# A change to a kernel

A Trainium2 kernel in raw Bass. Each change is traced through the code before it is run; then its result is given, and at the end why.

## The inputs

The reference program's inputs, by name, type and shape:

~~~text
L0_attn_a_x: float32 [16, 512, 128]
L0_attn_a_Wqk: float32 [128, 256]
L0_attn_a_bqk: float32 [256]
L0_attn_a_Wv: float32 [128, 128]
L0_attn_a_bv: float32 [128]
L0_attn_a_Wn: float32 [128, 16]
L0_attn_a_bn: float32 [16]
L0_attn_a_Wo: float32 [128, 128]
L0_attn_a_bo: float32 [128]
L0_attn_b_wq: float32 [128, 128]
L0_attn_b_bq: float32 [128]
L0_attn_b_wk: float32 [128, 128]
L0_attn_b_bk: float32 [128]
L0_attn_b_wv: float32 [128, 128]
L0_attn_b_bv: float32 [128]
L0_attn_b_wo: float32 [128, 128]
L0_attn_b_bo: float32 [128]
L0_ffn_router_w: float32 [128, 16]
L0_ffn_gate_w: float32 [16, 128, 128]
L0_ffn_up_w: float32 [16, 128, 128]
L0_ffn_down_w: float32 [16, 128, 128]
~~~

## The kernel

This version passes the check below. Parts that the changes do not touch are left out, as marked.

~~~python
from contextlib import ExitStack
import concourse.bass as bass
from concourse import mybir
F32 = mybir.dt.float32
BF16 = mybir.dt.bfloat16
I32 = mybir.dt.int32
U32 = mybir.dt.uint32
ALU = mybir.AluOpType
ACT = mybir.ActivationFunctionType
AX = mybir.AxisListType
P = 128
D = 128
H = 16
DH = D // H
GH = 4
NG = H // GH
E = 16
K = 2
B = 16
SEQ = 512
TB = SEQ // P
T = B * SEQ
NT = T // P
CAP = -(-T * K * 5 // (E * 4))
UT = 2
UR = UT * P
SPAN = K * CAP + UR
UNITS = 80
GU = 2
GT = GU * UT
GROUPS = UNITS // GU
NX = 4
assert UNITS >= T * K // UR + E - 1 and GROUPS % NX == 0
DUMMY = E * SPAN
UNSENT = DUMMY + UR
ZROW = UNITS * UR
TOPU = 6
# ... lines 38 to 43 stand in the diff
EPS = 1e-5
SCALE = float(DH) ** -0.5
CALLS = B + 3
LNMAX = -(-K * CAP // UR)
def build(nc, w, out):
    ctx = ExitStack()
    with ctx:
        def sb(name, shape, dt=F32):
            return ctx.enter_context(nc.sbuf_tensor(name, shape, dt))
        def pb(name):
            return ctx.enter_context(nc.psum_tensor(name, [P, 512], F32))
        def sem(name):
            return ctx.enter_context(nc.semaphore(name))
        disp = nc.dram_tensor("disp", [DUMMY + UR, D], F32).ap()
        ybuf = nc.dram_tensor("ybuf", [ZROW + P, D], F32).ap()
        qparts = [nc.dram_tensor(f"qparts{h}", [3, P, SEQ], BF16).ap() for h in range(2)]
        kparts = [nc.dram_tensor(f"kparts{h}", [3, P, SEQ], BF16).ap() for h in range(2)]
        xs = sb("xs", [P, NT, D])
        sent = sb("sent", [P, NT * K])
        expt = sb("expt", [P, NT * K])
        slots = sb("slots", [P, NT * K], I32)
        wts = sb("wts", [P, NT * K])
        gu_w = sb("gu_w", [P, E, 2 * D])
        dn_w = sb("dn_w", [P, E, D])
        rt_w = sb("rt_w", [P, E])
        a_wq = sb("a_wq", [P, D])
        a_wk = sb("a_wk", [P, D])
        a_wkv = sb("a_wkv", [P, 2 * D])
        a_wn = sb("a_wn", [P, E])
        a_wnr = sb("a_wnr", [P, D])
        a_wo = sb("a_wo", [P, D])
        b_wq = sb("b_wq", [P, D])
        b_wk = sb("b_wk", [P, D])
        b_wqv = sb("b_wqv", [P, 2 * D])
        b_wo = sb("b_wo", [P, D])
        cols = sb("cols", [P, 6])
        a_kvb = sb("a_kvb", [P, 2 * D])
        b_qvb = sb("b_qvb", [P, 2 * D])
        a_bo = sb("a_bo", [P, D])
        b_bo = sb("b_bo", [P, D])
        ident = sb("ident", [P, P])
        ones = sb("ones", [P, P])
        zeros = sb("zeros", [P, UT * D])
        onesb = sb("onesb", [P, P], BF16)
        before = sb("before", [P, P], BF16)
        causal = sb("causal", [P, P])
        block8 = sb("block8", [P, P])
# ... lines 91 to 214 left out
        bank = [pb(f"bank{i}") for i in range(2)] + [pair[i // 2][:, i % 2, :] for i in range(2 * RING)]
        names = ("w_in w_in2 stacks_zero vm_zero consts0 consts1 consts2 consts3 ms0 ms1 wnr x_in0 x_in1 bias_added " + " ".join(f"{k}_{n}" for k in ("att", "ffn") for n in "xn_ready tp_done xT_ready".split()) + " stats moments rs rstd_ready "
                 ""
                 "x1_ready logits_done lmax_done lsub_done lexp_done lsum_done linv_done top_done topi_done topf_done oneh_done "
                 "rank_done rkoh_done rk_done ohnew_done ohsum_done keep_done sbase_done soff_done sval_done sgo_done slots_ready "
# ... lines 220 to 233 left out
        def settle(eng):
            eng.sem_inc(s["settled"], 1)
        AHEAD = 16
        def each_batch(eng, body):
# ... lines 238 to 242 left out
            body(B - 2, B // 2 - 1, 0, fetch=False)
            body(B - 1, B // 2 - 1, 1, next=False, fetch=False)
        @block.sync
        def _(sp):
            for h in range(2):
                sp.sem_inc(s[f"y_out{h}"], AHEAD)
# ... lines 249 to 261 left out
            def stacks(n, i, h):
# ... lines 263 to 266 left out
                for m, (cq, ck) in enumerate(PRODUCTS):
                    rows = slice(m * DH, (m + 1) * DH)
                    for stack, parts, c in ((stackq, qparts, cq), (stackk, kparts, ck)):
                        sp.dma_start(stack[h][rows, :, :], parts[h][c].rearrange("(d h) t -> d h t", h=H)).then_inc(
# ... lines 271 to 297 left out
            def experts(layer):
# ... lines 299 to 333 left out
                sp.sem_inc(s["stored_all"], 1)
# ... lines 335 to 344 left out
        def _(pool):
            pool.sem_inc(s["xnf_free"], 2)
# ... lines 347 to 387 left out
            def send(g, i, h):
# ... lines 389 to 397 left out
                pool.sem_inc(s["xnf_free"], 1)
            def fetch(g, h):
                pool.wait_ge(s["slg_ready"], g + 1)
                settle(pool)
                for j in range(TB * K):
                    pool.indirect_dma_start(
                        out=yg[h][:, j, :], out_offset=None, in_=ybuf,
                        in_offset=bass.IndirectOffsetOnAxis(ap=slg[h][:, j:j + 1], axis=0),
                    ).then_inc(s[f"got{h}"], 16)
            def fetched(i, h):
                pool.wait_ge(s[f"got{h}"], (i + 1) * 16 * TB * K)
                pool.sem_inc(s["fetched"], 1)
            def add_bias(b, g, row):
                pool.wait_ge(s["att_xn_ready"], g + 1)
                settle(pool)
                xb = xs[:, tiles_of(b), :]
                pool.tensor_tensor(xb, xb, row[:, :].unsqueeze(1).to_broadcast([P, TB, D]), ALU.add).then_inc(s["bias_added"], 1)
            pool.wait_ge(s["w_in"], 16 * 13)
            def rests(n, k, q):
                pool.wait_ge(s["first_parts"], n + 1)
                settle(pool)
                pool.tensor_tensor(restq[:, :], qTs[q][:, :], part[0][:, 0, :], ALU.subtract)
                pool.tensor_tensor(restk[:, :], kTs[k][:, :], part[1][:, 0, :], ALU.subtract).then_inc(s["rest_ready"], 1)
                pool.wait_ge(s["second_parts"], n + 1)
                settle(pool)
                pool.tensor_tensor(part[0][:, 2, :], restq[:, :], part[0][:, 1, :], ALU.subtract)
                pool.tensor_tensor(part[1][:, 2, :], restk[:, :], part[1][:, 1, :], ALU.subtract).then_inc(s["third_parts"], 1)
            def masked_v(b, h, c, first=False):
                pool.wait_ge(s["tok_ready"], 2 * b + 2)
                if not first:
                    pool.wait_ge(s["pv_done"], (b - 1) * UA + GH * (c + 1))
                settle(pool)
                dst = vm[:, c, :].rearrange("p (j x) -> p j x", x=VSTEP)[:, :, 0:D].rearrange(
                    "p j (g y) -> p j g y", y=GH * DH)[:, :, :, 0:DH]
                src = toks[h][:, c, D:2 * D].rearrange("p (g j d) -> p j g d", g=NG, j=GH)
                pool.tensor_copy(dst, src).then_inc(s["vm_ready"], 1)
            def attention_a(b, u, h, last=True, next=True, fetch=True):
                if last:
                    add_bias(b - 1, b - 1, a_bo)
                if next:
                    rests(b + 1, 0, 1 - h)
                    for c in range(TB - 1):
                        masked_v(b + 1, 1 - h, c)
                if last:
                    send(b - 1, u + h - 1, 1 - h)
                if next:
                    masked_v(b + 1, 1 - h, TB - 1)
            rests(0, 0, 0)
            pool.wait_ge(s["vm_zero"], 1)
            for c in range(TB):
                masked_v(0, 0, c, True)
            each_batch(pool, attention_a)
            add_bias(B - 1, B - 1, a_bo)
            send(B - 1, B // 2 - 1, 1)
# ... lines 452 to 461 stand in the diff
                settle(pool)
                pool.tensor_scalar(sel[:, :], tokrow[:, :], idc[:, 0:1], None, ALU.is_equal).then_inc(s["selrow_done"], 1)
            def body(b, u, h, last=True, next=True, fetch_=True):
                if last:
                    add_bias(b - 1, b - 1 + B, b_bo)
                if fetch_:
                    fetch(b + 2, h)
                if last:
                    selected_rows(b - 1)
                if next:
                    rests(b + 1 + B, 1 - h, 0)
                if fetch_:
                    fetched(u + 1, h)
                if last:
                    send(b - 1 + B, u + h - 1 + B // 2, 1 - h)
            rests(B, 0, 0)
            each_batch(pool, lambda b, u, h, last=True, next=True, fetch=True: body(b, u, h, last, next, fetch))
            add_bias(B - 1, 2 * B - 1, b_bo)
            selected_rows(B - 1)
            send(2 * B - 1, B - 1, 1)
            pool.wait_ge(s["stored_all"], 2)
            fetch(B, 0)
            with pool.Fori(0, B // 2 - 1) as i:
                for h in range(2):
                    fetch(2 * i + h + 1 + B, 1 - h)
                    fetched(i + B // 2, h)
            fetch(2 * B - 1, 1)
            for h in range(2):
                fetched(B - 1, h)
        @block.scalar
        def _(act):
            act.sem_inc(s["hidT_ready"], 1)
            act.wait_ge(s["w_in"], 16 * 13)
            act.activation(a_wnr[:, :].rearrange("p (d h) -> p d h", h=H),
                           a_wn[:, :].unsqueeze(1).to_broadcast([P, DH, H]), ACT.Copy).then_inc(s["wnr"], 1)
            act.activation(cols[:, 2:3], cols[:, 5:6], ACT.Copy, scale=-1.0).then_inc(s["wnr"], 1)
            act.wait_ge(s["wnr"], 2)
            def turned(n, kind, dst, src=bank[0]):
                act.wait_ge(s[kind + "_tp_done"], n + 1)
                act.activation(dst[:, :], src[:, :], ACT.Copy).then_inc(s[kind + "_xT_ready"], 1)
            def apply_norm(b, n, dst, kind, q, call):
                act.wait_ge(s["rstd_ready"], call + 1)
                if kind == "ffn":
                    act.wait_ge(s["xnf_free"], n + 1)
                for j in range(TB):
                    at = q * TB + j
                    last = act.activation(dst[:, j, :], xs[:, b * TB + j, :], ACT.Identity, bias=nmr[:, at:at + 1],
# ... lines 509 to 528 left out
            def context_a(b):
                act.wait_ge(s["pv_done"], b * UA + UA)
                act.activation(ctxT[:, :], bank[1][:, :], ACT.Copy).then_inc(s["ctxT_ready"], 1)
            def attention_a(b, u, h, last=True, next=True, fetch=True):
# ... lines 533 to 536 left out
                if fetch:
# ... lines 538 to 560 left out
                def hT(g, h):
                    act.wait_ge(s["hid_tp"], g + 1 + base)
                    act.activation(hidT[h][:, :, :].rearrange("p j d -> p (j d)"), bank[1][:, :], ACT.Copy).then_inc(s["hidT_ready"], 1)
                xT(0, 0)
                silu(0, 0)
                xT(1, 1)
                silu(1, 1)
                xT(2, 0)
                hT(0, 0)
                with act.Fori(1, GROUPS // 2 - 1) as i:
                    for h in range(2):
                        silu(2 * i + h, h)
                        xT(2 * i + h + 1, 1 - h)
                        hT(2 * i + h - 1, 1 - h)
                silu(GROUPS - 2, 0)
                xT(GROUPS - 1, 1)
                hT(GROUPS - 3, 1)
                silu(GROUPS - 1, 1)
                hT(GROUPS - 2, 0)
                hT(GROUPS - 1, 1)
            experts(0)
            act.wait_ge(s["w_in2"], 16 * 13)
            def first_parts(n, k):
                act.wait_ge(s["bproj_done"], 2 * n + 1)
                act.activation(qT[:, :], bank[0][:, :], ACT.Identity, bias=cols[:, 3:4])
                act.activation(part[0][:, 0, :], bank[0][:, :], ACT.Identity, bias=cols[:, 3:4]).then_inc(s["q_parts"], 1)
                act.wait_ge(s["bproj_done"], 2 * n + 2)
                act.activation(kTs[k][:, :], bank[0][:, :], ACT.Identity, bias=cols[:, 4:5])
                act.activation(part[1][:, 0, :], bank[0][:, :], ACT.Identity, bias=cols[:, 4:5]).then_inc(s["first_parts"], 1)
            def selected_exp(b):
                act.wait_ge(s["aneg_done"], b + 1)
                act.activation(aexp[:, :], bank[1][:, :], ACT.Exp, bias=aneg[:, 0:1], scale=SCALE,
                               accum_out=asum[:, 0:1]).then_inc(s["aexp_done"], 1)
            def largest(b):
                act.wait_ge(s["mT_done"], b + 1)
                act.activation(mT[:, :], bank[0][0:H, :], ACT.Copy, scale=SCALE).then_inc(s["mTs_done"], 1)
            def turned_exp(b):
                act.wait_ge(s["aeT_done"], b + 1)
                act.activation(aexpT[:, :], bank[1][:, :], ACT.Copy).then_inc(s["aeT_ready"], 1)
            def finish(b):
                turned(b + B, "ffn", xfT)
                route_exp(b + B)
            def body(b, u, h, last=True, next=True, fetch=True):
                if last:
                    largest(b - 1)
                if next:
                    turned(b + 1 + B, "att", xnT)
# ... lines 608 to 617 stand in the diff
                if last:
                    finish(b - 1)
            apply_norm(0, B, xna, "att", 0, CALLS)
            turned(B, "att", xnT)
            first_parts(0, 0)
            second_parts(B)
            apply_norm(1, B + 1, xna, "att", 0, CALLS + 1)
            each_batch(act, body)
            largest(B - 1)
            selected_exp(B - 1)
            turned_exp(B - 1)
            apply_norm(B - 1, 2 * B - 1, xnf[1], "ffn", 0, B + 2 + CALLS)
            finish(B - 1)
            experts(1)
# ... lines 632 to 637 stand in the diff
            dve.wait_ge(s["consts2"], 1)
            dve.tensor_reduce(headof[:, :], headpos[:, :, :], AX.X, ALU.add)
            dve.tensor_reduce(inhead[:, :], block8[:, :].rearrange("p (g j d) -> p j g d", g=NG, j=GH)[:, :, :, 0],
                              AX.X, ALU.add).then_inc(s["consts3"], 1)
            def row_stats(call, batches):
                settle(dve)
                for q, b in enumerate(batches):
                    for j in range(TB):
                        last = dve.bn_stats(st[:, q * TB + j, :], xs[:, b * TB + j, :])
                last.then_inc(s["stats"], 1)
            def row_moments(call, W):
                dve.wait_ge(s["stats"], call + 1)
                settle(dve)
                for j in range(W):
                    last = dve.bn_aggr(mv[:, j, :], st[:, j, :])
                last.then_inc(s["moments"], 1)
                dve.wait_ge(s["moments"], call + 1)
                dve.tensor_scalar(lnv[:, 0:W], mv[:, 0:W, 1], EPS, None, ALU.add).then_inc(s["rs"], 1)
                dve.tensor_scalar(lnh[:, 0:W], mv[:, 0:W, 1], EPS, -0.5, ALU.add, ALU.mult)
                dve.wait_ge(s["rs"], call * 11 + 1)
                dve.tensor_scalar(lny[0][:, 0:W].bitcast(I32), lnv[:, 0:W].bitcast(I32), -0.5, float(0x5f3759df),
                                  ALU.mult, ALU.add).then_inc(s["rs"], 1)
            def newton(call, W, steps):
                for r in steps:
                    y, z = lny[r % 2], (lny[1 - r % 2] if r < 2 else rstd)
                    dve.wait_ge(s["rs"], call * 11 + 2 + 3 * r)
                    dve.tensor_tensor(lnt[:, 0:W], y[:, 0:W], y[:, 0:W], ALU.mult).then_inc(s["rs"], 1)
                    dve.wait_ge(s["rs"], call * 11 + 3 + 3 * r)
                    dve.tensor_tensor(lnu[:, 0:W], lnt[:, 0:W], lnh[:, 0:W], ALU.mult).then_inc(s["rs"], 1)
                    dve.wait_ge(s["rs"], call * 11 + 4 + 3 * r)
                    dve.scalar_tensor_tensor(out=z[:, 0:W], in0=lnu[:, 0:W], scalar=1.5, in1=y[:, 0:W],
                                             op0=ALU.add, op1=ALU.mult).then_inc(s["rs"], 1)
            def row_shift(call, W):
                dve.wait_ge(s["rs"], call * 11 + 11)
                dve.scalar_tensor_tensor(out=nmr[:, 0:W], in0=mv[:, 0:W, 0], scalar=-1.0, in1=rstd[:, 0:W],
                                         op0=ALU.mult, op1=ALU.mult).then_inc(s["rstd_ready"], 1)
            def norm(call, *batches, parts=range(5)):
                W = len(batches) * TB
                if 0 in parts:
                    row_stats(call, batches)
                if 1 in parts:
                    row_moments(call, W)
                if 2 in parts:
                    newton(call, W, (0,))
                if 3 in parts:
                    newton(call, W, (1,))
                if 4 in parts:
                    newton(call, W, (2,))
                    row_shift(call, W)
            def route_max(g, at):
                lg = at[:, 0:TB * E].rearrange("p (t e) -> p t e", e=E)
                dve.wait_ge(s["logits_done"], g + 1)
                dve.tensor_reduce(lmax[:, :], lg, AX.X, ALU.max).then_inc(s["lmax_done"], 1)
                dve.wait_ge(s["lmax_done"], g + 1)
                dve.tensor_tensor(lsub[:, :, :], lg, lmax[:, :].unsqueeze(2).to_broadcast([P, TB, E]),
                                  ALU.subtract).then_inc(s["lsub_done"], 1)
            def route_top(g):
                dve.wait_ge(s["lexp_done"], g + 1)
                settle(dve)
                for j in range(TB):
                    last = dve.max(top8[:, j, :], lexp[:, j, :])
                last.then_inc(s["top_done"], 1)
                dve.tensor_reduce(lsum[:, :], lexp[:, :, :], AX.X, ALU.add).then_inc(s["lsum_done"], 1)
                dve.wait_ge(s["top_done"], g + 1)
                settle(dve)
                for j in range(TB):
                    last = dve.max_index(top8i[:, j, :], top8[:, j, :], lexp[:, j, :])
                last.then_inc(s["topi_done"], 1)
                dve.wait_ge(s["lsum_done"], g + 1)
                dve.reciprocal(linv[:, :], lsum[:, :]).then_inc(s["linv_done"], 1)
                dve.wait_ge(s["topi_done"], g + 1)
                dve.tensor_copy(topf[:, :, :], top8i[:, :, 0:K]).then_inc(s["topf_done"], 1)
                dve.wait_ge(s["linv_done"], g + 1)
                dve.tensor_tensor(topw[:, :, :], top8[:, :, 0:K], linv[:, :].unsqueeze(2).to_broadcast([P, TB, K]), ALU.mult)
                dve.wait_ge(s["topf_done"], g + 1)
                for k in range(K):
                    last = dve.tensor_tensor(oneh[:, :, k, :], eiota[:, :].unsqueeze(1).to_broadcast([P, TB, E]),
                                             topf[:, :, k:k + 1].to_broadcast([P, TB, E]), ALU.is_equal)
                last.then_inc(s["oneh_done"], 1)
                dve.wait_ge(s["oneh_done"], g + 1)
                dve.tensor_reduce(ohnew[:, :], oneh[:, :, :, :].rearrange("p t k e -> p (k e) t"), AX.X,
                                  ALU.add).then_inc(s["ohnew_done"], 1)
                dve.tensor_scalar(sbase[:, :, :], topf[:, :, :], float(SPAN), None, ALU.mult).then_inc(s["sbase_done"], 1)
            def route_rows(b, g, h, at):
                dve.wait_ge(s["rank_done"], g + 1)
                dve.tensor_tensor(rkoh[:, :, :], at[:, P:2 * P].rearrange("p (t e) -> p t e", e=E),
                                  oneh[:, :, :, :].rearrange("p t k e -> p (t k) e"), ALU.mult).then_inc(s["rkoh_done"], 1)
                dve.wait_ge(s["ohnew_done"], g + 1)
# ... lines 726 to 732 stand in the diff
                dve.wait_ge(s["soff_done"], g + 1)
                dve.scalar_tensor_tensor(out=sval[:, :, :], in0=sbase[:, :, :], scalar=float(-UNSENT), in1=soff[:, :, :],
                                         op0=ALU.add, op1=ALU.add).then_inc(s["sval_done"], 1)
                dve.tensor_tensor(wts[:, bass.ds(b * TB * K, TB * K)].rearrange("p (t k) -> p t k", k=K),
                                  topw[:, :, :], keep[:, :, :], ALU.mult)
                dve.wait_ge(s["sval_done"], g + 1)
                dve.tensor_tensor(sgo[:, :, :], sval[:, :, :], kbase[:, :, :], ALU.add).then_inc(s["sgo_done"], 1)
                dve.wait_ge(s["sgo_done"], g + 1)
                dve.tensor_tensor(soff[:, :, :], sgo[:, :, :], keep[:, :, :], ALU.mult).then_inc(s["keep_done"], 1)
                dve.wait_ge(s["keep_done"], g + 1)
                dve.tensor_scalar(sli[h][:, :].rearrange("p (t k) -> p t k", k=K), soff[:, :, :], float(UNSENT), None,
                                  ALU.add).then_inc(s["slots_ready"], 1)
                dve.tensor_copy(expt[:, bass.ds(b * TB * K, TB * K)].rearrange("p (t k) -> p t k", k=K), topf[:, :, :])
                dve.tensor_scalar(sent[:, bass.ds(b * TB * K, TB * K)].rearrange("p (t k) -> p t k", k=K),
                                  soff[:, :, :], float(UNSENT), None, ALU.add).then_inc(s["w_ready"], 1)
            dve.wait_ge(s["w_in"], 16 * 13)
            def scaled_q(b, h):
                dve.wait_ge(s["einv_ready"], b + 1)
                dve.wait_ge(s["q_done"], b + 1)
                dve.scalar_tensor_tensor(out=qTs[h][:, :], in0=bank[0][:, :], scalar=cols[:, 0:1], in1=einv[:, :],
                                         op0=ALU.add, op1=ALU.mult).then_inc(s["qT_ready"], 1)
            def k_and_v(b, h, half):
                dve.wait_ge(s["kv_done"], 2 * b + half + 1)
                dve.tensor_tensor(toks[h][:, 2 * half:2 * half + 2, :], bank[3][:, :].rearrange("p (t n) -> p t n", t=2),
                                  a_kvb[:, :].unsqueeze(1).to_broadcast([P, 2, 2 * D]), ALU.add).then_inc(s["tok_ready"], 1)
            def masked_scores(b, n, first):
                if not (first and n < 4):
                    dve.wait_ge(s["pv_done"], b * UA + n - 3)
                dve.wait_ge(s["sc_done"], b * UA + n + 1)
                dve.tensor_tensor(pT[n % 4][:, :, :], bank[4 + n % 4].rearrange("p (j t) -> p j t", j=GH),
                                  causal[:, :].unsqueeze(1).to_broadcast([P, GH, P]), ALU.mult).then_inc(s["pT_ready"], 1)
            def masked_state(b, c):
                dve.wait_ge(s["state_done"], b * (TB - 1) + c + 1)
                dve.tensor_tensor(stm[c % 2][:, :].rearrange("p (h d) -> p h d", h=H),
                                  bank[2][:, 0:D].rearrange("p (h d) -> p h d", h=H),
                                  headof[:, :].unsqueeze(2).to_broadcast([P, H, DH]), ALU.mult).then_inc(s["stm_ready"], 1)
            def residual_a(b):
                dve.wait_ge(s["bias_added"], b + 1)
                dve.wait_ge(s["o_done"], b + 1)
                xb = xs[:, tiles_of(b), :]
                dve.tensor_tensor(xb, xb, bank[0][:, :].rearrange("p (t d) -> p t d", t=TB), ALU.add).then_inc(s["x1_ready"], 1)
                dve.wait_ge(s["x1_ready"], b + 1)
            def attention_a(b, u, h, last=True, next=True, fetch=True):
                for n in range(UA):
                    masked_scores(b, n, not last)
                    if n % NG == 2 and n // NG < TB - 1:
                        masked_state(b, n // NG)
                    if next and n == 2:
                        scaled_q(b + 1, 1 - h)
                    if last and n == 4:
# ... lines 783 to 800 stand in the diff
            scaled_q(0, 0)
            for half in range(2):
                k_and_v(0, 0, half)
            dve.wait_ge(s["x_in1"], 16)
            norm(1, 1)
            each_batch(dve, attention_a)
            b = B - 1
            residual_a(b)
            norm(B + 2, b)
            route_max(b, bank[0])
            route_top(b)
            route_rows(b, b, 1, bank[0])
            def tables(layer):
                n = [layer * 17]
                def link(ins):
                    n[0] += 1
                    ins.then_inc(s["tb"], 1)
                    dve.wait_ge(s["tb"], n[0])
                def wide(t):
                    return t[:, :]
                tc = unitcol[:, 0:1].to_broadcast([P, E])
                dve.wait_ge(s["counts_done"], layer + 1)
                link(dve.tensor_scalar(cnt[:, :, :], bank[1][:, 0:K * E].rearrange("p (k e) -> p k e", k=K),
                                       float(CAP), None, ALU.min))
                dve.tensor_tensor(tailf[:, :], ebase[:, :], cnt[:, 1, :], ALU.add)
                link(dve.tensor_tensor(ntok[:, :], cnt[:, 0, :], cnt[:, 1, :], ALU.add))
                link(dve.tensor_tensor(over[:, :, :], ntok[:, :].unsqueeze(2).to_broadcast([P, E, LNMAX]),
                                       mstep[:, :].unsqueeze(1).to_broadcast([P, E, LNMAX]), ALU.is_gt))
                link(dve.tensor_reduce(ntile[:, :], over[:, :, :], AX.X, ALU.add))
                link(dve.tensor_tensor_scan(tend[:, :], ones[:, 0:E], ntile[:, :], 0.0, ALU.mult, ALU.add))
                link(dve.tensor_tensor(tstart[:, :], tend[:, :], ntile[:, :], ALU.subtract))
                dve.tensor_tensor(past[:, :], tc, wide(tend), ALU.is_ge)
                dve.tensor_tensor(reached[:, :], tc, wide(tstart), ALU.is_ge)
                link(dve.scalar_tensor_tensor(out=rowof[:, :], in0=tstart[:, :], scalar=float(-UR), in1=ebase[:, :],
                                              op0=ALU.mult, op1=ALU.add))
                dve.tensor_tensor(here[:, :], reached[:, :], past[:, :], ALU.subtract)
                dve.tensor_reduce(texp[:, :], past[:, :], AX.X, ALU.add)
                link(dve.tensor_tensor(rowof[:, :], rowof[:, :], cnt[:, 0, :], ALU.subtract))
                dve.tensor_reduce(hsum[:, :], here[:, :], AX.X, ALU.add)
                dve.tensor_scalar(texpc[:, :], texp[:, :], float(E - 1), None, ALU.min)
                dve.tensor_scalar(tlin[:, :], unitcol[:, :], float(UR), float(-DUMMY), ALU.mult, ALU.add)
                link(dve.tensor_tensor(toff[:, :], here[:, :], wide(rowof), ALU.mult))
                dve.tensor_reduce(toffs[:, :], toff[:, :], AX.X, ALU.add)
                link(dve.tensor_tensor(tlin2[:, :], tlin[:, :], hsum[:, :], ALU.mult))
                link(dve.scalar_tensor_tensor(out=trow[:, :], in0=tlin2[:, :], scalar=float(DUMMY), in1=toffs[:, :],
                                              op0=ALU.add, op1=ALU.add))
                dve.tensor_copy(tails[0:1, :], tailf[0:1, :]).then_inc(s["tables"], 1)
# ... lines 848 to 952 left out
            def body(b, u, h, last=True, next=True, fetch=True):
                for n in range(PAIRS):
                    largest(b, h, n)
                    if fetch and n == 0:
# ... lines 957 to 971 left out
                    if fetch and n == 18:
# ... lines 973 to 975 left out
                    if fetch and n == 19:
# ... lines 977 to 979 left out
                    if fetch and n == 20:
                        dve.wait_ge(s["combined"], b + 3)
                    if 20 <= n < 24:
                        norm(b + 2 + CALLS, *([b - 1] if last else []), *([b + 2] if fetch else []),
                             parts=((0,), (1,), (2,), (3, 4))[n - 20])
# ... lines 985 to 994 left out
            norm(CALLS, 0)
# ... lines 996 to 1000 left out
            norm(CALLS + 1, 1)
# ... lines 1002 to 1005 left out
            selected_q(b)
            selected_max(b)
            context(b)
            context_out(b)
            residual(b)
            norm(B + 2 + CALLS, b)
            route_max(b + B, bank[1])
            route_top(b + B)
            route_rows(b, b + B, 1, bank[1])
            tables(1)
            experts(1)
            dve.wait_ge(s["w_ready"], 2 * B)
            indices(0, 0)
            with dve.Fori(0, B // 2 - 1) as i:
                for h in range(2):
                    indices(2 * i + h + 1, 1 - h)
                    add_first(2 * i + h, h, 2 * i + h + B)
                    add_second(2 * i + h, h, 2 * i + h + B)
            indices(B - 1, 1)
            for h in range(2):
                add_first(B - 2 + h, h, 2 * B - 2 + h)
                add_second(B - 2 + h, h, 2 * B - 2 + h)
        @block.tensor
        def _(pe):
            def turn(n, kind, src, dst=bank[0]):
                pe.wait_ge(s[kind + "_xn_ready"], n + 1)
                for j in range(TB):
                    last = pe.transpose(dst[:, j * P:(j + 1) * P], src[:, j, :], ident[:, :])
                last.then_inc(s[kind + "_tp_done"], 1)
            def logits(g, lg):
                pe.wait_ge(s["ffn_xT_ready"], g + 1)
                for j in range(TB):
                    last = pe.matmul(lg[:, j * E:(j + 1) * E], xfT[:, j * P:(j + 1) * P], rt_w[:, :], start=True, stop=True)
                last.then_inc(s["logits_done"], 1)
            def ranks(g, lg):
                pe.wait_ge(s["oneh_done"], g + 1)
                KE = K * E
                rk = lg[:, P:2 * P]
                pe.matmul(rk.rearrange("p (t n) -> p t n", n=KE), onesb[:, :],
                          ohsum[:, :].unsqueeze(1).to_broadcast([P, TB, KE]), start=True, stop=False)
                for j in range(TB - 1):
                    pe.matmul(lg[:, P + (j + 1) * KE:2 * P].rearrange("p (t n) -> p t n", n=KE), onesb[:, :],
                              oneh[:, j, :, :].rearrange("p k e -> p (k e)").unsqueeze(1).to_broadcast([P, TB - 1 - j, KE]),
                              start=False, stop=False)
                pe.matmul(rk, before[:, :], oneh[:, :, :, :].rearrange("p t k e -> p (t k e)"), start=False,
                          stop=True).then_inc(s["rank_done"], 1)
            pe.wait_ge(s["consts3"], 1)
# ... lines 1053 to 1061 stand in the diff
                pe.matmul(bank[3][:, :], a_wk[:, :], xnT[:, :], start=True, stop=True).then_inc(s["k_done"], 1)
            def project_kv(b, half):
                if half:
                    pe.wait_ge(s["tok_ready"], 2 * b + 1)
                else:
                    pe.wait_ge(s["kT_ready"], b + 1)
                for j in range(2):
                    t = 2 * half + j
                    last = pe.matmul(bank[3][:, j * 2 * D:(j + 1) * 2 * D], xnT[:, t * P:(t + 1) * P], a_wkv[:, :],
                                     start=True, stop=True)
                last.then_inc(s["kv_done"], 1)
            def scores_a(b, h, n, first):
                c, g = n // NG, n % NG
                if not (first and n < 4):
                    pe.wait_ge(s["pT_ready"], b * UA + n - 3)
                for j in range(GH):
                    last = pe.matmul(bank[4 + n % 4][:, j * P:(j + 1) * P], stackk[h][:, GH * g + j, c * P:(c + 1) * P],
                                     stackq[h][:, GH * g + j, c * P:(c + 1) * P], start=True, stop=True)
                last.then_inc(s["sc_done"], 1)
            def state(b, h, c):
                if c:
                    pe.wait_ge(s["stm_ready"], b * (TB - 1) + c)
                else:
                    pe.wait_ge(s["tok_ready"], 2 * b + 2)
                pe.matmul(bank[2][:, 0:D], toks[h][:, c, 0:D], toks[h][:, c, D:2 * D], start=(c == 0), stop=True,
                          skip_group_check=True).then_inc(s["state_done"], 1)
            def values(b, h, n):
                c, g = n // NG, n % NG
                if g == 0 and c:
                    pe.wait_ge(s["stm_ready"], b * (TB - 1) + c)
                    pe.matmul(bank[1][:, c * P:(c + 1) * P], stm[(c - 1) % 2][:, :], qTs[h][:, c * P:(c + 1) * P],
                              start=True, stop=False, skip_group_check=True)
                pe.wait_ge(s["pT_ready"], b * UA + n + 1)
                pe.wait_ge(s["vm_ready"], b * TB + c + 1)
                for j in range(GH):
                    last = pe.matmul(bank[1][32 * g:32 * g + 32, c * P:(c + 1) * P],
                                     vm[:, c, j * P + 32 * g:j * P + 32 * g + 32], pT[n % 4][:, j, :],
                                     start=(c == 0 and j == 0), stop=(j == GH - 1), skip_group_check=True)
# ... lines 1100 to 1105 stand in the diff
            def attention_a(b, u, h, last=True, next=True, fetch=True):
                pe.wait_ge(s[f"stack_in{h}"], (u + 1) * 32 * len(PRODUCTS))
                for n in range(UA):
                    scores_a(b, h, n, not last)
# ... lines 1110 to 1122 stand in the diff
                        if next:
                            pe.wait_ge(s["qT_ready"], b + 2)
                        out_a(b - 1)
                    if next and n == 5:
# ... lines 1127 to 1142 stand in the diff
            each_batch(pe, attention_a)
            b = B - 1
            out_a(b)
            turn(b, "ffn", xnf[1])
            logits(b, bank[0])
            ranks(b, bank[0])
            def tables(layer):
                pe.wait_ge(s["ohsum_done"], B * (layer + 1))
                pe.matmul(bank[1][:, 0:K * E], onesb[:, :], ohsum[:, :], start=True, stop=True).then_inc(s["counts_done"], 1)
                pe.wait_ge(s["tb"], 17 * layer + 11)
                for n, src in enumerate((trow, texpc)):
                    last = pe.matmul(bank[1][0:1, n * UNITS:(n + 1) * UNITS], src[:, 0:1], ident[:, 0:UNITS], start=True, stop=True)
                last.then_inc(s["table_done"], 1)
            def experts(layer):
                base = layer * GROUPS
                pe.wait_ge(s["tables"], 2 * (layer + 1))
                pe.wait_ge(s["w_in2"], 16 * 13)
                def turn_x(g, r, i):
                    pe.wait_ge(s[f"xe_in{r}"], (i + 1 + layer * (GROUPS // NX)) * 16 * GU)
                    for j in range(GT):
                        last = pe.transpose(bank[0][:, j * P:(j + 1) * P], xe[r][:, j, :], ident[:, :])
                    last.then_inc(s["xe_tp"], 1)
                def experts_of(g):
                    return [pe.value_load(table[0:1, bass.ds(g * GU + u + UNITS, 1)], min_val=0, max_val=E - 1) for u in range(GU)]
                def gate_up(g, h, ex):
                    pe.wait_ge(s["xeT_ready"], g + 1 + base)
                    for j in range(GT):
                        last = pe.matmul(bank[3 + 2 * h + j // 2][:, j % 2 * 2 * D:(j % 2 + 1) * 2 * D], xeT[h][:, j, :],
                                         gu_w[:, bass.ds(ex[j // UT], 1), :].rearrange("p a n -> p (a n)"), start=True, stop=True)
                    last.then_inc(s["gu_done"], 1)
                def turn_h(g, h):
                    pe.wait_ge(s["hid_done"], g + 1 + base)
                    pe.wait_ge(s["hidT_ready"], g + base + 1)
                    for j in range(GT):
                        last = pe.transpose(bank[1][:, j * P:(j + 1) * P], hid[h][:, j, :], ident[:, :])
                    last.then_inc(s["hid_tp"], 1)
                def down(g, h, ex):
                    pe.wait_ge(s["hidT_ready"], g + 2 + base)
                    pe.wait_ge(s["y_ready"], g + base + 1)
                    for j in range(GT):
                        last = pe.matmul(bank[7][:, j * D:(j + 1) * D], hidT[h][:, j, :],
                                         dn_w[:, bass.ds(ex[j // UT], 1), :].rearrange("p a n -> p (a n)"), start=True, stop=True)
                    last.then_inc(s["y_done"], 1)
                def stage(g, r, i, known, edge=None):
                    h = r % 2
                    ex = experts_of(g)
                    if edge is None or edge >= 2:
# ... lines 1190 to 1230 left out
            def scores(b, h, n, first):
# ... lines 1232 to 1234 left out
                elif not first:
# ... lines 1236 to 1278 left out
            def body(b, u, h, last=True, next=True, fetch=True):
# ... lines 1280 to 1365 left out
~~~

## The check

Each version is built for the chip and then run in the instruction-level simulator with its race detector on. The run must end, and the outputs must be finite and agree with the reference within bounds. A version can fail by a data race, a semaphore race, a deadlock, NaN or inf, wrong values, a read of memory that it has not written, or a refusal by the build. The simulator fills memory that was never written with NaN and refuses most reads of bytes that still belong to an earlier tile.

## Change 1, to the kernel above

~~~diff
--- before.py
+++ after.py
@@ -38,6 +38,7 @@
 PRODUCTS = ((0, 0), (0, 1), (0, 2), (1, 0), (1, 1), (1, 2), (2, 0), (2, 1))
 STACK = DH * len(PRODUCTS)
 UA = TB * NG
+LAG = 3
 RING = 3
 PAIRS = TB * H // 2
 SLOTU = 8
@@ -452,10 +453,10 @@
             pool.wait_ge(s["w_in2"], 16 * 13)
             pool.wait_ge(s["stored_all"], 1)
             fetch(0, 0)
+            fetch(1, 1)
             fetched(0, 0)
             pool.memset(stackk[1][STACK:P, :, :], 0.0)
             pool.memset(stackq[1][STACK:P, :, :], 0.0).then_inc(s["zeroed_q"], 1)
-            fetch(1, 1)
             fetched(0, 1)
             def selected_rows(b):
                 pool.wait_ge(s["idc_done"], b + 1)
@@ -608,10 +609,10 @@
                     first_parts(b + 1, 1 - h)
                 if last:
                     selected_exp(b - 1)
+                    turned_exp(b - 1)
                 if next:
                     second_parts(b + 1 + B)
                 if last:
-                    turned_exp(b - 1)
                     apply_norm(b - 1, b - 1 + B, xnf[1 - h], "ffn", 0, b + 2 + CALLS)
                 if fetch:
                     apply_norm(b + 2, b + 2 + B, xna, "att", int(last), b + 2 + CALLS)
@@ -632,6 +633,7 @@
         @block.vector
         def _(dve):
             dve.sem_inc(s["y_ready"], 1)
+            dve.sem_inc(s["rk_done"], 1)
             for t in (*stackq, *stackk):
                 last = dve.memset(t[STACK:P, :, :], 0.0)
             last.then_inc(s["stacks_zero"], 1)
@@ -726,7 +728,7 @@
                 dve.tensor_tensor(ohsum[:, :], ohsum[:, :], ohnew[:, :], ALU.add).then_inc(s["ohsum_done"], 1)
                 dve.wait_ge(s["rkoh_done"], g + 1)
                 dve.tensor_reduce(rank[:, :, :].rearrange("p t k -> p (t k)"), rkoh[:, :, :], AX.X, ALU.add).then_inc(s["rk_done"], 1)
-                dve.wait_ge(s["rk_done"], g + 1)
+                dve.wait_ge(s["rk_done"], g + 2)
                 dve.tensor_scalar(keep[:, :, :], rank[:, :, :], float(CAP), None, ALU.is_lt)
                 dve.tensor_tensor(soff[:, :, :], rank[:, :, :], ksign[:, :, :], ALU.mult).then_inc(s["soff_done"], 1)
                 dve.wait_ge(s["sbase_done"], g + 1)
@@ -783,18 +785,17 @@
                         residual_a(b - 1)
                     if fetch and n == 4:
                         dve.wait_ge(s[f"x_in{h}"], 16 * (u + 2))
-                    if 4 <= n < 8:
-                        norm(b + 2, *([b - 1] if last else []), *([b + 2] if fetch else []),
-                             parts=((0,), (1,), (2,), (3, 4))[n - 4])
+                    if 4 <= n < 9:
+                        norm(b + 2, *([b - 1] if last else []), *([b + 2] if fetch else []), parts=(n - 4,))
                     if next and n == 6:
                         k_and_v(b + 1, 1 - h, 0)
                     if next and n == 10:
                         k_and_v(b + 1, 1 - h, 1)
-                    if last and n == 11:
+                    if last and n == 12:
                         route_max(b - 1, bank[0])
-                    if last and n == 12:
+                    if last and n == 13:
                         route_top(b - 1)
-                    if last and n == 14:
+                    if last and n == 15:
                         route_rows(b - 1, b - 1, 1 - h, bank[0])
             dve.wait_ge(s["x_in0"], 16)
             norm(0, 0)
@@ -1053,9 +1054,11 @@
             pe.wait_ge(s["wnr"], 1)
             pe.wait_ge(s["w_in"], 16 * 13)
             pe.wait_ge(s["stacks_zero"], 1)
-            def project_nq(b):
+            def project_nq(b, first=False):
                 pe.wait_ge(s["att_xT_ready"], b + 1)
                 pe.matmul(bank[3][:, :], a_wnr[:, :], xnT[:, :], start=True, stop=True).then_inc(s["n_done"], 1)
+                if not first:
+                    pe.wait_ge(s["rk_done"], b - 1)
                 pe.matmul(bank[0][:, :], a_wq[:, :], xnT[:, :], start=True, stop=True).then_inc(s["q_done"], 1)
             def project_k(b):
                 pe.wait_ge(s["einv_ready"], b + 1)
@@ -1100,6 +1103,7 @@
                 last.then_inc(s["pv_done"], 1)
             def out_a(b):
                 pe.wait_ge(s["ctxT_ready"], b + 1)
+                pe.wait_ge(s["rk_done"], b + 1)
                 for j in range(TB):
                     last = pe.matmul(bank[0][:, j * D:(j + 1) * D], ctxT[:, j * P:(j + 1) * P], a_wo[:, :], start=True, stop=True)
                 last.then_inc(s["o_done"], 1)
@@ -1110,13 +1114,13 @@
                     if next and n == 0:
                         turn(b + 1, "att", xna, bank[3])
                     if next and n == 1:
-                        project_nq(b + 1)
+                        project_nq(b + 1, not last)
                     if next and n == 2:
                         project_k(b + 1)
-                    if n == 2 and last:
+                    if n == LAG and last:
                         pe.wait_ge(s["ctxT_ready"], b)
-                    if n >= 2:
-                        values(b, h, n - 2)
+                    if n >= LAG:
+                        values(b, h, n - LAG)
                     if n % NG == 1 and n // NG < TB - 1:
                         state(b, h, n // NG)
                     if last and n == 3:
@@ -1127,16 +1131,16 @@
                         project_kv(b + 1, 0)
                     if next and n == 8:
                         project_kv(b + 1, 1)
-                    if last and n == 9:
+                    if last and n == 11:
                         turn(b - 1, "ffn", xnf[1 - h])
-                    if last and n == 10:
+                    if last and n == 12:
                         logits(b - 1, bank[0])
-                    if last and n == 14:
+                    if last and n == 15:
                         ranks(b - 1, bank[0])
-                values(b, h, UA - 2)
-                values(b, h, UA - 1)
+                for n in range(UA - LAG, UA):
+                    values(b, h, n)
             turn(0, "att", xna, bank[3])
-            project_nq(0)
+            project_nq(0, True)
             project_k(0)
             for half in range(2):
                 project_kv(0, half)
~~~

### Trace

1. Hunks in order.
- `LAG = 3`: a constant, the distance from `scores_a` to `values`.
- Pool, layer-2 prologue: `fetch(1, 1)` moves ahead of `fetched(0, 0)` and the two memsets (`yg[1]`, `slg[1]`, `got1`).
- ACT layer-2 body: `turned_exp(b - 1)` moves ahead of `second_parts(b + 1 + B)` (`bank[1]`, `aexpT`).
- DVE start: one extra `rk_done` increment.
- `route_rows`: the wait on `rk_done` becomes g + 2.
- DVE `attention_a`: norm parts spread over n = 4..8; routing calls move to n = 12, 13, 15.
- PE `project_nq`: a `first` flag and a wait on `rk_done` before the write to `bank[0]`.
- PE `out_a`: a wait on `rk_done`.
- PE `attention_a`: `values` lags by 3; turn, logits and ranks move to 11, 12, 15; the tail issues three `values`.

2. `rk_done` counts. After `dve.sem_inc(s["rk_done"], 1)` the value is 1. Each `route_rows(g)` adds one on its `tensor_reduce`, so after batch g it is g + 2, exactly what `wait_ge(s["rk_done"], g + 2)` asks. For g = 0 that is 2, for g = 15 it is 17, and for layer 2, g = 31, it is 33. All increments come from DVE, and the extra one precedes every rank reduction with many waits between. No increment from another engine can fill a count in the printed lines.

3. PE waits on it. At batch b, `project_nq(b + 1, not last)` waits for b, meaning b - 1 rank reductions, so `route_rows(0..b-2)` have passed. At b = 0 `last` is false, so the wait is skipped. At b = 1 the value 1 is already there. At b = 7 it needs 7, reached by `route_rows(5)`, which DVE runs at n = 15 of batch 6. At b = 14 it needs 14, reached by `route_rows(12)` in batch 13. `out_a(b - 1)` waits for b: the same counts. The last `out_a(15)` needs 16, given by `route_rows(14)` in batch 15. None needs a later DVE action.

4. Is `bank[0]` safe now that ranks run at trip 15? The readers are `rkoh` from `at[:, P:2 * P]`, then the reduction of `rkoh`, which waits `rkoh_done`, then `rk_done`. Routing at n = 15 stands after `masked_scores(15)`, so `pT_ready` no longer covers it. The next `bank[0]` write is q of `project_nq` at trip 1, held by `rk_done`. In batch 15, where there is no next, `out_a` holds the same. The n matmul before the wait goes to `bank[3]`. That suspicion closes on `pe.wait_ge(s["rk_done"], b - 1)`.

5. Remaining `bank[0]` order within batch b. q is read by `scaled_q` at DVE n = 2; PE waits `qT_ready` b + 2 before `out_a(b - 1)` at trip 3. `residual_a` reads it at n = 4. `turn` at trip 11 waits `ffn_xn_ready`, which needs the norm that ran after the residual. `logits` waits `ffn_xT_ready`, so ACT has read the bank. `ranks` waits `oneh_done`, after `route_max` has read the logits. The Trainium skill's PSUM page makes simultaneous access by two engines to one bank and quadrant an error; each pair here has a semaphore.

6. LAG and the rings. Trip n issues `scores_a(n)`, then `values(n - 3)`. `masked_scores(n)` waits `pv_done` for `values(n - 4)`, issued at trip n - 1. Trip 3: scores 3, values 0, which needs `pT_ready` 1. DVE n = 4 waits pv 1 (trip 3) and sc 5 (trip 4). Trip 15: scores 15 needs masked 11; values 12 needs masked 12 and `stm_ready` count 3 from n = 10. The tail issues 13, 14, 15. Counts stay in the order 0..15, 16 per batch, so every `pv_done` constant still holds. Next batch n = 0 needs values 12. With a ring of four `pT`, lag 3 leaves one entry and no cycle; lag 4 would close it.

7. `stm`: `masked_state(2)` overwrites `stm[0]` at DVE n = 10, after waiting for values 0..6; its reader is values 4. `masked_state(0)` of the next batch comes after masked 2, which waited for values 0..14 of the previous batch; the reader there was values 12. `masked_state(1)` at n = 6 overwrites `stm[1]`, last read by values 8 of the previous batch. `state(c)` still waits `stm_ready` for c = 1 and 2. All hold.

8. `bank[1]`: `if n == LAG and last` waits `ctxT_ready` b directly before values 0, the first write. The start flags keep their order: the `start=True` state matmul for c clears bits only when the earlier columns are complete, as values 4c follows 4c - 1 in issue order.

9. Does moved routing deadlock? DVE n = 8 finishes the norm; ACT can then apply it, and PE trip 11 turns. `logits` at trip 12 follows scores 12, so DVE passes masked 12 and waits in `route_max`; PE does not need later DVE work for logits. `route_top` at 13 gives `oneh_done`; PE trips 13 and 14 need only masked up to 11. Trip 15 issues ranks, and DVE n = 15 passes masked 15, since scores 15 precedes ranks and values 11 was trip 14. Pool `send(b - 1)` then passes, and its later `masked_v` serves the next batch's values 12. The ACT body of `attention_a` is partly left out; the printed dependencies show no cycle.

10. Norm parts: `parts=(n - 4,)` for n = 4..8 gives 0,1,2,3,4. `newton` waits `call * 11 + 2 + 3 * r` in the same sequence, and `row_shift` asks 11: two from moments, nine from Newton. The batches in the call stay the same for all five trips. `nmr` is now written later, so its earlier ACT readers have no less time.

11. `sli[1 - h]` written at n = 15 was last read by `send(b - 3)`. `apply_norm` for ffn waits `xnf_free` b, two initial plus b - 2 sends, and the chain to routing passes through it. Closed.

12. Pool prologue: `fetch(1, 1)` waits `slg_ready` 2. If DVE produced the second indices only after consuming `fetched` 1, this would hang. Those DVE lines (985 to 1005) are left out. The printed final stage issues `indices(2 * i + h + 1, ...)` before `add_first(2 * i + h, ...)`, which would suit the early fetch. `got1` has its own count, and `fetched(0, 1)` still follows `fetched(0, 0)`. Whether `yg[1]` shares bytes with anything is not printed.

13. ACT: `turned_exp(b - 1)` needs `aeT_done`, after `selected_exp`, which directly precedes it. `second_parts` feeds the next batch's parts, and Pool's `rests(b + 1 + B)` follows `selected_rows(b - 1)`. A cycle would need the PE transpose of `aexp` to wait for the next batch's second parts; PE's layer-2 body is left out and nothing printed points that way. `bank[1]` is read earlier, still after its producer.

14. Weighing. The riskiest new access is the q write into `bank[0]` after the later ranks, closed by the `rk_done` wait with matching counts. The residual risk is the two layer-2 reorderings, whose partners are unseen; a hang would be the likeliest failure there. The forecast is a pass.

Verdict before the run: it passes the check (chance of passing: 80 in 100).

### Result

The version passed the check.

## Why change 1 passed

A near version failed with a data race:

~~~text
PsumBankConflict: PSUM bank conflict (core 0): PE WRITE(bank0) and the earlier DVE READ(bank0) both use PSUM bank 6, partitions 0-31, and nothing orders them: the earlier instruction is DVE instruction #1294 and engine PE is only synchronized with DVE instructions through #1293.
Prior Instruction I-4889 : DVE TensorTensor wait:S[rank_done]>=15 out=[dt.float32@rkoh_set:[[128, 128], [1, 128]]] in=[dt.float32@bank0_set+128:[[512, 128], [1, 128]], dt.bfloat16@oneh_set:[[128, 128], [1, 128]]] op=AluOpType.mult  update:S[rkoh_done]++1
[cut]
~~~

From that version to this one:

~~~diff
--- before.py
+++ after.py
@@ -1104,4 +1104,5 @@
             def out_a(b):
                 pe.wait_ge(s["ctxT_ready"], b + 1)
+                pe.wait_ge(s["rk_done"], b + 1)
                 for j in range(TB):
                     last = pe.matmul(bank[0][:, j * D:(j + 1) * D], ctxT[:, j * P:(j + 1) * P], a_wo[:, :], start=True, stop=True)
~~~

The place nearest to breaking is `bank[0]` after the last routing inside the loop. `route_rows(b - 1, ...)` now runs at n = 15, after `masked_scores(15)`, so `pT_ready` no longer shows PE that the ranks were read. In the kernel before the change it ran at n = 14, and `values(b, h, UA - 1)` waited for the later masked scores.

For most batches the next write is q in `project_nq`, held by `pe.wait_ge(s["rk_done"], b - 1)`. Batch 15 has `next=False`, so after `route_rows(13)` the next write is `out_a(14)` at trip 3, which stands behind the `pT_ready` wait of values 0. After `route_rows(14)`, at the end of batch 15, no later batch follows; `out_a(15)` comes straight after the loop. Its `ctxT_ready` wait reaches back only to `masked_scores(15)`. The added `pe.wait_ge(s["rk_done"], b + 1)` asks for 16: one initial increment plus the reductions for g = 0 to 14.

The near version differs by that line alone. Its message names the DVE multiply waiting `rank_done>=15`, so g = 14, the read in `route_rows(14)`. PE knew DVE through #1293, and the read is #1294. The PE instruction is not named; it is likely the first matmul of `out_a(15)`.

The deciding rule is in the message: two engines on one PSUM bank and partitions need an order. The Trainium skill's PSUM page calls such an overlap a collision on the chip; that was not run there.

The trace in hindsight. The forecast was right. Steps 3 and 4 decided it: value 16 for `out_a(15)`, and "where there is no next, `out_a` holds the same".

Step 4 is loose in "The readers are `rkoh` ..., then the reduction of `rkoh`": in `route_rows` the multiply alone reads the bank; the reduction reads `rkoh`.

Step 6 is false in "lag 4 would close it". `scores_a(4)` waits only for masked 0, then trip 4 would issue values 0, freeing masked 4. On the printed ring waits alone the first cycle is at lag 8, where `scores_a(8)` needs masked 4, which needs values 0; with `project_kv(b + 1, 1)` at trip 8, which waits for `k_and_v` at DVE n = 6 and so for values 2, it is already at lag 7.

Steps 12 and 13 rested on left-out lines, as step 9 did in part; the run settles the layer-2 order for the simulator.

To carry over. When a PSUM read moves behind the instruction whose semaphore used to cover it, find the bank's next writer on every path, including the end of the last batch, and recount the wait that orders it.
